# Convolution, causal multi-head attention and gated low-rank-expert feed-forward block

A Trainium2 kernel in raw Bass, and a series of changes to it. Each change is traced through the code, then its result is given.

The kernel runs three phases, and in each of them every engine has one instruction stream ordered against the others by semaphore counts. The convolution takes 48 steps j, four per unit over 12 units u, in three sweeps that each put a different form of the eight weight chunks into `w`, a view of `attn.arena`. ACT writes the rounded HI part of inputs and weights, DVE subtracts it to form the LO part, and PE adds the products in the six PSUM banks of `acc`. ACT then evacuates each unit in three pieces of two banks and counts them on `evac`, which PE awaits before it writes those banks for the next unit. Before the first step PE runs 52 warm-up matmuls on `zeros`, the last 256 words of the arena, into `attn.banks[7]`.

## The inputs

The reference program's inputs, by name, type and shape:

~~~text
L0_attn_inputs: float32 [2, 2048, 1024]
L0_attn_conv_w: float32 [3, 1024, 768]
L0_attn_conv_b: float32 [768]
L0_attn_wq: float32 [256, 16, 64]
L0_attn_bq: float32 [16, 64]
L0_attn_wk: float32 [256, 16, 64]
L0_attn_bk: float32 [16, 64]
L0_attn_wv: float32 [256, 16, 64]
L0_attn_bv: float32 [16, 64]
L0_attn_wo: float32 [16, 64, 256]
L0_attn_bo: float32 [256]
L0_attn_proj_w: float32 [256, 1024]
L0_attn_proj_b: float32 [1024]
L0_ffn_W_base: float32 [1024, 1024]
L0_ffn_b_base: float32 [1024]
L0_ffn_W_gate: float32 [8, 1024]
L0_ffn_W_thr: float32 [1, 1024]
L0_ffn_b_thr: float32 [1]
L0_ffn_A: float32 [8, 16, 1024]
L0_ffn_B: float32 [8, 1024, 16]
~~~

## The kernel

This version passes the check below. Parts that the changes do not touch are left out, as marked.

~~~python
import math
from collections import namedtuple
from contextlib import ExitStack
import numpy as np
import concourse.bass as bass
from concourse import mybir
F32 = mybir.dt.float32
F32R = mybir.dt.float32r
ALU = mybir.AluOpType
ACT = mybir.ActivationFunctionType
AX_X = mybir.AxisListType.X
P = 128
BATCH, SEQ, DM = 2, 2048, 1024
TOK = BATCH * SEQ
STAGES = 4
TAPS = 3
WB = 256
HEADS, DH = 16, 64
HE = HEADS * DH
EXPERTS, RANK = 8, 16
ER = EXPERTS * RANK
ST = 512
NST = TOK // ST
ST_SEQ = SEQ // ST
BLK = ST // P
NBLK = TOK // P
CC = DM // P
CF = 3 * WB // P
KC = WB // P
HP = HEADS // 2
XS = 3
WCOLS = DM + ER + EXPERTS + 2
GATE0 = DM + ER
MAIN = 768
TAILW = WCOLS - MAIN
TAIL_PITCH = 512
TAIL_DM = DM - MAIN
BANKS = ((0, 384), (384, MAIN), (MAIN, WCOLS))
QUAD = 4
UT = 1024
UQ = UT // QUAD
NU = TOK // UT
CPG = 2
GRAN = CC // CPG
FP = CF // 2
CHUNK = 2 * 2 * CF * P
ARENA = CC * CHUNK
MASK_ROWS = P // QUAD
MASK_STORES = QUAD
SCRATCH = 20880
SMALL = 80992
SCORE_SMALL = 81152
Phase = namedtuple("Phase", "sync gpsimd scalar vector tensor")
LAST = BANKS[2][1] - BANKS[2][0]
EPS = 1e-5
SCORE_SCALE = 1.0 / 8.0
MASKED = -1e30
LOWEST = -3.0e38
MAX_THRESHOLD, SCALING = 1.0 / 8.0, 2.0
HI, LO = 0, 1
PASSES = ((HI, HI), (HI, LO), (LO, HI))
class AttentionStart:
    V, K, Q = (4, 6), (2, 4), (0, 2)
    WV, WK, WQ, WO = range(4)
    NW = KC * HE
    def __init__(self, ctx, nc):
        def sb(name, shape, dt):
            return ctx.enter_context(nc.sbuf_tensor(name, shape, dt))
        def sem(name):
            return ctx.enter_context(nc.semaphore(name))
        NW, TILE = self.NW, CF * ST
        self.banks = [ctx.enter_context(nc.psum_tensor(f"bank{chr(97 + i)}", [P, ST], F32)) for i in range(8)]
# ... lines 73 to 96 left out
    def at(self, name, shape, dt, offset):
        assert 0 <= offset and offset + 4 * math.prod(shape[1:]) <= 4 * SCRATCH, name
        return self.nc.alloc_sbuf_tensor_at(name, shape, dt, offset=self.base + offset)
def conv_phase(ctx, nc, xT, conv_w, conv_b, convT, attn, attn_w, q_bias, k_bias, v_bias, o_bias):
    SW = 3
    U = SW * NU
    J = GRAN * U
    ST_E = FP * NU
    n_of = [0, 1, 2, 3, 1, 2, 3, 0, 0, 1, 2, 3]
    CE_FIRST = (4, 28)
    M_COUNT = FP
    WR = 3
    KTAPS = CF * P
    def sweep_of(j):
        return j // (GRAN * NU)
    def ce_index(j):
        if CE_FIRST[0] <= j < GRAN * NU:
            return j - CE_FIRST[0]
        if CE_FIRST[1] <= j < 2 * GRAN * NU:
            return j - CE_FIRST[1] + GRAN * (NU - 1)
        return None
    def ce_source(j):
        n, g = n_of[j // GRAN], j % GRAN
        return GRAN * (n - 1) + g if n else GRAN * (NU - 1) + g
    def pieces(j):
        return [(u, p) for u in range(NU, U) for p in range(FP) if GRAN * u + 6 + p == j]
    def sem(name):
        return ctx.enter_context(nc.semaphore(name))
    w = attn.arena[:].rearrange("p (c i k n) -> p c i k n", c=CC, i=2, k=2)
    craw = attn.craw[:].rearrange("p f n -> p (f n)")
    T = attn.at("x_planes", [P, 2, 3, CPG, UQ], F32, 0)
    XR = CPG * QUAD * (UQ + 1)
    xraws = attn.at("x_raw", [P, 2, XR], F32, 62944)
    ybuf = attn.at("conv_y", [P, TAPS * KTAPS], F32, 53728)
    wraw = [a.rearrange("p (k n) -> p k n", k=TAPS)
            for a in (craw[:, 0:TAPS * KTAPS], attn.stages[:, 0:TAPS * KTAPS], ybuf[:])]
    lbuf = attn.at("conv_l", [P, 2 * QUAD * UQ], F32, 45536)
    xs = attn.at("x_split", [P, XS, 2, 2, CPG, UQ], F32R, 12768)
    mbuf = attn.at("conv_m", [P, 2, 2 * 2 * UQ], F32, 37344)
    mask4 = attn.at("mask_by_phase", [MASK_ROWS, QUAD, P], F32, 81440)
    bias = attn.at("conv_bias", [P, CF], F32, 80960)
    table = attn.at("table_load", [P, 2], F32, SCORE_SMALL + 256)[:]
    HALF = 2 * 2 * UQ
    xraw = [xraws[:, i, :].rearrange("p (c r n) -> p c r n", c=CPG, r=QUAD) for i in range(2)]
    ce = [lbuf[:, i * HALF:(i + 1) * HALF].rearrange("p (k c n) -> p k c n", k=2, c=CPG) for i in range(2)]
    def pair_view(a):
        return a.rearrange("p (f k n) -> p f k n", f=2, k=2)
    m = [pair_view(mbuf[:, i, :]) for i in range(2)] + [pair_view(attn.out[:].rearrange("p f n -> p (f n)"))]
    L = [lbuf[:].rearrange("p (i f k n) -> p i f k n", i=2, f=2, k=2),
         xraws[:, 1, 0:2 * HALF].rearrange("p (i f k n) -> p i f k n", i=2, f=2, k=2)]
    Y = [ybuf[:, 0:2 * HALF].rearrange("p (f n) -> p f n", f=2),
         xraws[:, 0, 0:2 * HALF].rearrange("p (f n) -> p f n", f=2)]
    ce_dram = nc.dram_tensor("ce_scratch", [GRAN * NU, P, 2, CPG, UQ], F32).ap()
    m_dram = nc.dram_tensor("m_scratch", [NU, FP, P, 2, 2, UQ], F32).ap()
    sd_dram = nc.dram_tensor("sd_scratch", [NU, FP, P, 2, 2, UQ], F32).ap()
    acc = [bank[:].rearrange("p (k n) -> p k n", k=2) for bank in attn.banks[0:CF]]
    bias_loaded = sem("conv_bias_loaded")
    w_loaded = [sem(f"conv_w_loaded{i}") for i in range(WR)]
    w_step, w_mix = sem("conv_w_summed"), sem("conv_w_mixed")
    w_hi, w_lo = sem("conv_w_hi"), sem("conv_w_lo")
    x_loaded = [sem(f"x_loaded{i}") for i in range(2)]
    t_loaded = [sem(f"planes_loaded{i}") for i in range(2)]
    x_step, x_mix, x_hi, x_lo = sem("x_step"), sem("x_mixed"), sem("x_hi"), sem("x_lo")
    x_used = sem("x_used")
    first_loaded, first_mix = sem("first_x_loaded"), sem("first_x_mixed")
    first_hi, first_lo = sem("first_x_hi"), sem("first_x_lo")
    first_w_loaded, first_w_hi, first_w_lo = sem("first_w_loaded"), sem("first_w_hi"), sem("first_w_lo")
    WARM = 52
    zeros, warm_ready = attn.arena[:, ARENA - UQ:ARENA], sem("warm_ready")
    FIRST_COLS = slice(0, CF * P // 2), slice(CF * P // 2, CF * P)
    ce_ready, ce_stored = sem("ce_ready"), [sem(f"ce_stored{i}") for i in range(2)]
    acc_done, m_free = sem("conv_acc_done"), sem("conv_m_free")
    m_stored = [sem(f"conv_m_stored{i}") for i in range(M_COUNT)]
    sd_stored = [sem(f"conv_sd_stored{i}") for i in range(M_COUNT)]
    l_loaded = [sem(f"conv_l_loaded{i}") for i in range(2)]
    fin_step = sem("conv_finish_step")
    evac, fin_done = attn.evac, attn.fin_done
    y_stored = attn.y_stored
    stored = attn.stored
    def sync(sp):
        def load_x(j):
            if j >= 2:
                sp.wait_ge(x_mix, j - 1)
                if ce_index(j - 2) is not None:
                    sp.wait_ge(ce_ready, ce_index(j - 2) + 1)
            sp.dma_start(xraw[j % 2], xT[n_of[j // GRAN], j % GRAN]).then_inc(x_loaded[j % 2], 16)
        def load_w(n):
            if n >= WR:
                sp.wait_ge(w_lo, n - WR + 1)
            if n < CC:
                sp.dma_start(wraw[n % WR][:, 0:TAPS:2, :],
                             conv_w[n % CC][:, 0:TAPS:2, :]).then_inc(w_loaded[n % WR], 16)
            else:
                sp.dma_start(wraw[n % WR], conv_w[n % CC]).then_inc(w_loaded[n % WR], 16)
        def load_first_w(h):
            sp.dma_start(wraw[0][:, 0:TAPS:2, FIRST_COLS[h]],
                         conv_w[0][:, 0:TAPS:2, FIRST_COLS[h]]).then_inc(first_w_loaded if h == 0 else w_loaded[0], 16)
        def store_ce(j):
            q = ce_index(j)
            sp.wait_ge(ce_ready, q + 1)
            sp.dma_start(ce_dram[q], ce[q % 2]).then_inc(ce_stored[q % 2], 16)
        def load_planes(j):
            q = ce_source(j)
            sp.wait_ge(x_lo, j - 1)
            sp.wait_ge(ce_stored[q % 2], 16 * (q // 2 + 1))
            sp.dma_start(T[:, j % 2, 0:3:2], ce_dram[q]).then_inc(t_loaded[j % 2], 16)
        def store_sd(u, p):
            e = FP * (u - NU) + p
            sp.wait_ge(fin_done, e + 1)
            sp.dma_start(sd_dram[n_of[u], p], m[p]).then_inc(sd_stored[p], 16)
        def load_l(u, p):
            e = FP * (u - 2 * NU) + p
            if e == 0:
                for i in range(2):
                    sp.wait_ge(ce_stored[i], 16 * GRAN * NU // 2)
                for i in range(M_COUNT):
                    sp.wait_ge(m_stored[i], 16 * NU)
# ... lines 214 to 226 left out
        def load_attn_w(n):
            if n > attn.WK:
                sp.wait_ge(attn.w_lo, n)
            sp.dma_start(attn.stage, attn_w[n]).then_inc(attn.stage_loaded, 16)
        def load_first_weights():
            sp.wait_ge(w_lo, SW * CC)
            sp.dma_start(craw[:, 0:attn.NW], attn_w[attn.WV]).then_inc(attn.wv_loaded, 16)
            load_attn_w(attn.WK)
        def load_first_tile():
            sp.wait_ge(attn.w_lo, attn.WV + 1)
            sp.wait_ge(y_stored[0], 64)
            sp.wait_ge(y_stored[1], 32)
# ... lines 239 to 241 left out
        def load_biases():
            for b, src in ((attn.bq, q_bias), (attn.bk, k_bias), (attn.bv, v_bias.partition_broadcast(P)),
                           (attn.bo, o_bias)):
                sp.dma_start(b[:], src).then_inc(attn.bias_loaded, 16)
        def store_masks():
            sp.wait_ge(attn.masks, MASK_STORES + 1)
            for r in range(MASK_STORES):
                sp.dma_start(attn.mask[r * MASK_ROWS:(r + 1) * MASK_ROWS, :], mask4[:, r, :]).then_inc(stored, 16)
        sp.dma_start(xraw[0][:, 0], xT[n_of[0], 0][:, 0]).then_inc(first_loaded, 16)
        load_first_w(0)
# ... lines 252 to 309 left out
    def gpsimd(pool):
        nc.gpsimd.memset(zeros.bitcast(F32), 0.0).then_inc(warm_ready, 1)
        nc.gpsimd.memset(table, 0.0).then_inc(attn.zeroed, 1)
        nc.gpsimd.memset(mask4[:], 0.0).then_inc(attn.zeroed, 1)
        nc.gpsimd.memset(attn.ident[:], 0.0).then_inc(attn.zeroed, 1)
        pool.wait_ge(attn.zeroed, 3)
        for r in range(QUAD):
            rows = mask4[:, r, :].rearrange("p (k n) -> p k n", k=QUAD)
            nc.gpsimd.affine_select(out=rows, in_=rows, compare_op=ALU.is_ge, fill=MASKED, base=r,
                                    pattern=[[-1, QUAD], [-QUAD, MASK_ROWS]],
                                    channel_multiplier=QUAD).then_inc(attn.masks, 1)
        nc.gpsimd.affine_select(out=attn.ident[:], in_=attn.ident[:], compare_op=ALU.not_equal, fill=1.0, base=0,
                                pattern=[[-1, P]], channel_multiplier=1).then_inc(attn.masks, 1)
    def scalar(act):
        def wait_used(j):
            u, g = j // GRAN, j % GRAN
            if g == GRAN - 1:
                act.wait_ge(acc_done, FP * (u + 1))
            else:
                act.wait_ge(x_used, (GRAN - 1) * u + g + 1)
        def split_x(j):
            act.wait_ge(x_mix, j + 1)
            if j >= XS:
                wait_used(j - XS)
            nc.scalar.activation(xs[:, j % XS, HI], T[:, j % 2, 0:2], ACT.Copy).then_inc(x_hi, 1)
        def split_weights(n):
            s, c = n // CC, n % CC
            if s == 0:
                act.wait_ge(w_loaded[n % WR], 16 * (n // WR + 1))
            else:
                act.wait_ge(w_mix, n - CC + 1)
                wait_used(GRAN * NU * s - GRAN + c // CPG)
            nc.scalar.activation(w[:, c, HI], wraw[n % WR][:, 0:TAPS:2, :], ACT.Copy).then_inc(w_hi, 1)
        def evacuate(u, pieces=range(FP)):
            s = u // NU
            for p in pieces:
                e = FP * u + p
                act.wait_ge(acc_done, e + 1)
                dst = m[p]
                if 0 < u <= NU:
                    act.wait_ge(m_stored[p], 16 * u)
                elif NU < u <= 2 * NU:
                    act.wait_ge(sd_stored[p], 16 * (u - NU))
                elif u > 2 * NU:
                    act.wait_ge(m_free, FP * (u - 2 * NU - 1) + p + 1)
                if e == ST_E:
                    act.wait_ge(bias_loaded, 16)
                for f in range(2):
                    bank = acc[2 * p + f]
                    if s == 0:
                        last = nc.scalar.activation(dst[:, f], bank[:], ACT.Copy)
                    elif s == 1:
                        nc.scalar.activation(dst[:, f, 0, :], bank[:, 0, :], ACT.Identity, scale=-1.0 / 6.0,
                                             bias=bias[:, 2 * p + f:2 * p + f + 1])
                        last = nc.scalar.activation(dst[:, f, 1, :], bank[:, 1, :], ACT.Copy, scale=-1.0 / 6.0)
                    else:
                        last = nc.scalar.activation(dst[:, f], bank[:], ACT.Copy, scale=1.0 / 24.0)
                last.then_inc(evac, 1)
                if s == 0:
                    act.wait_ge(evac, e + 1)
                    act.dma_start(m_dram[n_of[u], p], dst).then_inc(m_stored[p], 16)
        def split_attn(n, raw, loaded, count, after):
            act.wait_ge(loaded, count)
            wait_used(after - 1)
            nc.scalar.activation(attn.w[n][:, HI, :], raw, ACT.Copy).then_inc(attn.w_hi, 1)
        def split_first_x(c):
            act.wait_ge(first_mix if c == 0 else x_mix, 1)
            nc.scalar.activation(xs[:, 0, HI, :, c, :], T[:, 0, 0:2, c, :], ACT.Copy).then_inc(first_hi if c == 0 else x_hi, 1)
        def split_first_weights(h):
            act.wait_ge(first_w_loaded if h == 0 else w_loaded[0], 16)
            nc.scalar.activation(w[:, 0, HI, :, FIRST_COLS[h]], wraw[0][:, 0:TAPS:2, FIRST_COLS[h]],
                                 ACT.Copy).then_inc(first_w_hi if h == 0 else w_hi, 1)
        act.wait_ge(attn.zeroed, 1)
        nc.scalar.activation(table[:, 1:2], table[:, 0:1], ACT.Copy)
        split_first_x(0)
        split_first_weights(0)
        split_first_weights(1)
        split_weights(1)
        split_first_x(1)
        for j in range(1, J):
            if j < GRAN:
                split_weights(CPG * j)
            if j == GRAN + 1:
                evacuate(0, (0, 1))
            split_x(j)
            if j < GRAN:
                split_weights(CPG * j + 1)
            if j == GRAN + 1:
                evacuate(0, (2,))
            elif j > GRAN + 1 and j % GRAN == 1:
                evacuate(j // GRAN - 1)
            for s in range(1, SW):
                g = j - (GRAN * NU * s - 1)
                if 0 <= g < GRAN:
                    for n in range(CPG * g, CPG * g + CPG):
                        split_weights(CC * s + n)
        split_attn(attn.WV, craw[:, 0:attn.NW], attn.wv_loaded, 16, J - 3)
        split_attn(attn.WK, attn.stage, attn.stage_loaded, 16, J - 2)
        act.wait_ge(attn.c_loaded, 32)
        wait_used(J - 2)
        for a, b in (attn.V, attn.K, attn.Q):
            nc.scalar.activation(attn.cs[:, HI, a:b, :], attn.craw[:, a:b, :], ACT.Copy).then_inc(attn.c_hi, 1)
        evacuate(U - 1, (0, 1))
        split_attn(attn.WQ, attn.stage, attn.stage_loaded, 32, J - 1)
        evacuate(U - 1, (2,))
    def vector(dve):
        steps = {"x": 0, "w": 0, "f": 0}
        def step(op, kind, eng_sem):
            op.then_inc(eng_sem, 1)
            steps[kind] += 1
            return steps[kind]
        def stt(out, a, scalar, b, op0=ALU.mult, op1=ALU.add):
            return nc.vector.scalar_tensor_tensor(out=out, in0=a, scalar=scalar, in1=b, op0=op0, op1=op1)
        def mix(j):
            t, s = T[:, j % 2], sweep_of(j)
            if j >= 2:
                dve.wait_ge(x_lo, j - 1)
            if s == 2:
                dve.wait_ge(t_loaded[j % 2], 16 * ((j - 2 * GRAN * NU) // 2 + 1))
                first = step(stt(t[:, 1], t[:, 2], -2.0, t[:, 0]), "x", x_step)
                dve.wait_ge(x_step, first)
                stt(t[:, 0], t[:, 2], 2.0, t[:, 0]).then_inc(x_mix, 1)
                return
            dve.wait_ge(x_loaded[j % 2], 16 * (j // 2 + 1))
            src = xraw[j % 2]
            d = [src[:, :, r % QUAD, r // QUAD:r // QUAD + UQ] for r in range(6)]
            if s == 0:
                a = step(stt(t[:, 0], d[2], -5.0, d[4]), "x", x_step)
                b = step(stt(t[:, 1], d[3], -5.0, d[5]), "x", x_step)
            else:
                step(stt(t[:, 0], d[2], -4.0, d[4]), "x", x_step)
                a = b = step(stt(t[:, 2], d[1], -4.0, d[3]), "x", x_step)
            dve.wait_ge(x_step, a)
            if s == 0:
                stt(t[:, 0], t[:, 0], 0.25, d[0])
                dve.wait_ge(x_step, b)
                stt(t[:, 1], d[1], 4.0, t[:, 1]).then_inc(x_mix, 1)
            else:
                c = step(nc.vector.tensor_tensor(t[:, 1], t[:, 0], t[:, 2], ALU.subtract), "x", x_step)
                dve.wait_ge(x_step, c)
                nc.vector.tensor_tensor(t[:, 0], t[:, 0], t[:, 2], ALU.add).then_inc(x_mix, 1)
            q = ce_index(j)
            if q is not None:
                if q >= 2:
                    dve.wait_ge(ce_stored[q % 2], 16 * (q // 2))
                nc.vector.tensor_tensor(ce[q % 2][:, 0], d[4], d[2], ALU.subtract)
                nc.vector.tensor_tensor(ce[q % 2][:, 1], d[3], d[1], ALU.subtract).then_inc(ce_ready, 1)
        def split_x(j):
            dve.wait_ge(x_hi, j + 1)
            nc.vector.tensor_tensor(xs[:, j % XS, LO], T[:, j % 2, 0:2], xs[:, j % XS, HI].bitcast(F32),
                                    ALU.subtract).then_inc(x_lo, 1)
        def mix_weights(n):
            r = wraw[n % WR]
            dve.wait_ge(w_loaded[n % WR], 16 * (n // WR + 1))
            if n < 2 * CC:
                a = step(nc.vector.tensor_tensor(r[:, 2, :], r[:, 0, :], r[:, 2, :], ALU.add), "w", w_step)
                dve.wait_ge(w_step, a)
                b = step(nc.vector.tensor_tensor(r[:, 0, :], r[:, 2, :], r[:, 1, :], ALU.add), "w", w_step)
                dve.wait_ge(w_step, b)
                nc.vector.tensor_tensor(r[:, 2, :], r[:, 2, :], r[:, 1, :], ALU.subtract).then_inc(w_mix, 1)
            else:
                a = step(stt(r[:, 2, :], r[:, 2, :], 4.0, r[:, 0, :]), "w", w_step)
# ... lines 472 to 475 left out
        def split_weights(n):
            c = n % CC
            dve.wait_ge(w_hi, n + 1)
            nc.vector.tensor_tensor(w[:, c, LO], wraw[n % WR][:, 0:TAPS:2, :], w[:, c, HI].bitcast(F32),
                                    ALU.subtract).then_inc(w_lo, 1)
        def finish_first(u, p):
            e = FP * (u - NU) + p
# ... lines 483 to 487 left out
        def finish_second(u, p, halves=(0, 1)):
            e = FP * (u - 2 * NU) + p
            if 0 in halves:
                dve.wait_ge(evac, FP * u + p + 1)
                if e == 0:
                    dve.wait_ge(w_lo, SW * CC)
                elif e == 1:
                    dve.wait_ge(x_mix, 2 * GRAN * NU)
# ... lines 496 to 502 left out
            if 0 in halves:
                y2 = step(nc.vector.tensor_tensor(y[2], a[:, :, 0], a[:, :, 1], ALU.add), "f", fin_step)
                nc.vector.tensor_tensor(y[1], a[:, :, 0], a[:, :, 1], ALU.subtract).then_inc(m_free, 1)
                dve.wait_ge(l_loaded[e % 2], 32 * (e // 2 + 1))
                dve.wait_ge(fin_step, y2)
# ... lines 508 to 521 left out
        def split_attn(n, raw):
            dve.wait_ge(attn.w_hi, n + 1)
            nc.vector.tensor_tensor(attn.w[n][:, LO, :], raw, attn.w[n][:, HI, :].bitcast(F32),
                                    ALU.subtract).then_inc(attn.w_lo, 1)
        def change_weights(j):
            for s in range(1, SW):
# ... lines 528 to 545 left out
        def split_first_x(c):
            dve.wait_ge(first_hi if c == 0 else x_hi, 1)
            nc.vector.tensor_tensor(xs[:, 0, LO, :, c, :], T[:, 0, 0:2, c, :], xs[:, 0, HI, :, c, :].bitcast(F32),
                                    ALU.subtract).then_inc(first_lo if c == 0 else x_lo, 1)
        def split_first_weights(h):
            dve.wait_ge(first_w_hi if h == 0 else w_hi, 1)
            nc.vector.tensor_tensor(w[:, 0, LO, :, FIRST_COLS[h]], wraw[0][:, 0:TAPS:2, FIRST_COLS[h]],
                                    w[:, 0, HI, :, FIRST_COLS[h]].bitcast(F32),
                                    ALU.subtract).then_inc(first_w_lo if h == 0 else w_lo, 1)
        mix_first(0)
        split_first_x(0)
# ... lines 557 to 579 left out
        for n, (a, b) in enumerate((attn.V, attn.K, attn.Q)):
            dve.wait_ge(attn.c_hi, n + 1)
            nc.vector.tensor_tensor(attn.cs[:, LO, a:b, :], attn.craw[:, a:b, :],
                                    attn.cs[:, HI, a:b, :].bitcast(F32), ALU.subtract).then_inc(attn.c_lo, 1)
        finish_second(U - 1, 0, (0,))
        split_attn(attn.WQ, attn.stage)
        attn.finish_conv = finish_second
    def tensor(pe):
# ... lines 588 to 594 left out
            if c == CC - 1 and f % 2 == 1:
                last.then_inc(acc_done, 1)
            return last
        def wait_bank(u, f):
            if u > 0 and f % 2 == 0:
                pe.wait_ge(evac, FP * (u - 1) + f // 2 + 1)
        pe.wait_ge(warm_ready, 1)
        for _ in range(WARM):
            nc.tensor.matmul(attn.banks[7][:, 0:UQ], zeros[:, 0:P], zeros, start=True, stop=True)
        for u in range(U):
            for g in range(GRAN):
                j = GRAN * u + g
                chunks = range(CPG * g, CPG * g + CPG)
                if j > 0:
                    pe.wait_ge(x_lo, j + 1)
                if u % NU == 0 and g < GRAN - 1:
                    for c in chunks:
                        if j == 0:
                            pe.wait_ge(first_lo if c == 0 else x_lo, 1)
                        pe.wait_ge(first_w_lo if c == 0 and j == 0 else w_lo,
                                   1 if c == 0 and j == 0 else CC * (u // NU) + c + 1)
                        for f in range(CF):
                            if j == 0 and c == 0 and f == CF // 2:
                                pe.wait_ge(w_lo, 1)
                            if c == 0:
                                wait_bank(u, f)
                            last = products(j, c, f)
                else:
                    if u % NU == 0:
                        pe.wait_ge(w_lo, CC * (u // NU + 1))
                    for f in range(CF):
                        if g == 0:
# ... lines 627 to 632 left out
class FfnStart:
    LAST_TAILS = 2
    def __init__(self, ctx, nc, attn, proj_w, ffn_w, lora_b):
        def sem(name):
            return ctx.enter_context(nc.semaphore(name))
        def parts(a, n):
            return attn.arena[:, a:a + 2 * n].rearrange("p (i n) -> p i n", i=2)
# ... lines 640 to 692 left out
    LN_STEPS = 3
    def split_high(self, nc, n, scale=1.0):
        for dst, a, b in self.weights[n][1]:
            last = nc.scalar.activation(dst[:, HI, :], self.stage[n % STAGES][:, a:b], ACT.Copy, scale=scale)
        return last
# ... lines 698 to 734 left out
def attention_phase(ctx, nc, convT, attn, yT, ffn, x, y_blocks, proj_b):
    PAIRS = NST * HP
    def sem(name):
        return ctx.enter_context(nc.semaphore(name))
# ... lines 739 to 756 left out
    FIRST_KQ = {0: (attn.banks[7], attn.banks[0]), 1: attn.banks[2:4], 2: (attn.banks[5], attn.banks[4])}
    FIRST_V = (attn.banks[6], attn.banks[5], attn.banks[4], attn.banks[7])
    def rows(j):
        return slice(j * DH, (j + 1) * DH)
    def wqkv(n, part, kc, cols):
        return w[n][:, part, :].rearrange("p (k n) -> p k n", k=KC)[:, kc, cols]
    def wo(part, s, cols):
        return w[attn.WO][:, part, :].rearrange("p (k n) -> p k n", k=HP)[:, s, cols]
# ... lines 765 to 777 left out
    V, K, Q = attn.V, attn.K, attn.Q
    STEPS = HP // 2
    LAST_STEP = STEPS - 1
    def pair(t, s):
        return HP * t + s
    def exists(t, s):
        return not isinstance(t, int) or 0 <= pair(t, s) < PAIRS
    def tiles(eng, tile):
        tile(0)
        with eng.Fori(1, NST - 1) as t:
            tile(t)
        tile(NST - 1)
    def is_last(t):
        return isinstance(t, int) and t == NST - 1
    POOL_SHARE, AFTER_SCORES_SEEN, ROOT_AHEAD = (1, 2, 3, 4, 6, 7), 4, 6
    ffn.y_ready, ffn.Y_COUNT = y_ready, KC * NST
    first_res = ffn.xt[:, 0, :]
    def v_group(t, s):
        return pair(t, s) + BLK, s % BLK, slice(ST, 2 * ST) if s < BLK else slice(0, ST)
    def sync(sp):
# ... lines 798 to 802 left out
        def store(t):
            sp.wait_ge(y_ready, KC * t + KC)
            sp.dma_start(yT[t], y).then_inc(stored, 16)
# ... lines 806 to 818 left out
        for n, (src, _, cols) in enumerate(ffn.weights):
            if n == ffn.AFTER_V:
                store(NST - 2)
            if n >= STAGES:
                sp.wait_ge(ffn.w_lo[n - STAGES], 1)
            sp.dma_start(ffn.stage[n % STAGES][:, 0:cols], src).then_inc(ffn.w_loaded[n % STAGES], 16)
        store(NST - 1)
    def gpsimd(pool):
# ... lines 827 to 829 left out
        with pool.Fori(1, NST) as t:
            for n, (a, b) in ((0, V), (2, Q)):
                pool.wait_ge(c_hi, 3 * t + n + 1)
                pool.wait_ge(c_lo, 3 * t + n)
                nc.gpsimd.tensor_tensor(cs[:, LO, a:b, :], craw[:, a:b, :], cs[:, HI, a:b, :].bitcast(F32),
                                        ALU.subtract).then_inc(c_lo, 1)
        pool.wait_ge(ffn.pb_loaded, 16)
        for i in range(2):
            pool.wait_ge(ffn.x_loaded[i], 16)
            nc.gpsimd.tensor_tensor(ffn.xt[:, i, :], ffn.xt[:, i, :], ffn.pb[:], ALU.add).then_inc(ffn.xb_ready, 1)
        for n in POOL_SHARE:
# ... lines 841 to 844 left out
            pool.wait_ge(ffn.w_hi, n + 1)
            ffn.split_low(nc.gpsimd, n).then_inc(ffn.w_lo[n], 1)
    def scalar(act):
        def split(parts):
            for a, b in parts:
                nc.scalar.activation(cs[:, HI, a:b, :], craw[:, a:b, :], ACT.Copy).then_inc(c_hi, 1)
        def kq_out(g, s, first=False):
            bank_k, bank_q = FIRST_KQ[g] if first else (ps_k[s % 2], ps_q[s % 2])
            act.wait_ge(qk_done, 2 * g + 1)
            nc.scalar.activation(k[:, s % 2, :], bank_k[:], ACT.Identity, bias=bk[:, s:s + 1]).then_inc(k_ready, 1)
            act.wait_ge(qk_done, 2 * g + 2)
            nc.scalar.activation(q[:, s % 2, :], bank_q[:], ACT.Identity, bias=bq[:, s:s + 1]).then_inc(q_ready, 1)
        def exp(g, s):
            for h in range(2):
                act.wait_ge(ntop_ready, 2 * g + h + 1)
                for i in range(h * BLK, (h + 1) * BLK):
                    last = nc.scalar.activation(probs[:, s % 2, i, :], probs[:, s % 2, i, :], ACT.Exp,
                                                bias=ntop[:, s % 2, i:i + 1], scale=SCORE_SCALE,
                                                accum_out=total[:, s % 2, i:i + 1])
            last.then_inc(exps, 1)
        def probsT_out(g, s):
            act.wait_ge(t_done, 2 * g + 1)
            nc.scalar.activation(probsT[s % 2][:, 0, :], ps_t[s % 2][0][:], ACT.Copy).then_inc(t0_ready, 1)
        def heads_out(g, s):
            act.wait_ge(o_done, g + 1)
            nc.scalar.activation(oT[:, s % 2, HI, :], ps_o[s % 2][:], ACT.Copy).then_inc(o_hi, 1)
        def out(t):
            act.wait_ge(stored, 16 * (MASK_STORES + t))
            for m in range(KC):
                act.wait_ge(y_done, KC * t + m + 1)
                nc.scalar.activation(y[:, m, :], ps_y[m][:], ACT.Identity, bias=bo[:, m:m + 1]).then_inc(y_ready, 1)
        def split_ffn(n):
            act.wait_ge(ffn.w_loaded[n % STAGES], 16 * (n // STAGES + 1))
            if n >= ffn.AFTER_V:
                act.wait_ge(v_done, PAIRS)
            if n >= ffn.AFTER_QK:
                act.wait_ge(qk_done, 2 * PAIRS)
            if n >= ffn.AFTER_HEADS:
                act.wait_ge(o_done, PAIRS)
            if n >= ffn.AFTER_SCORES:
                act.wait_ge(s_done, 2 * PAIRS)
            ffn.split_high(nc, n, SCALING if n == 0 else 1.0).then_inc(ffn.w_hi, 1)
        def split_y():
            for i in range(2):
                act.wait_ge(ffn.y_loaded[i], 16)
                nc.scalar.activation(ffn.ys[:, i, HI, :, :], ffn.yr[:, i, :, :], ACT.Copy).then_inc(ffn.y_hi, 1)
# ... lines 891 to 910 left out
        def tile(t):
            for m in range(STEPS):
# ... lines 913 to 926 left out
                    act.wait_ge(c_loaded, 32 * (t + 2))
                    act.wait_ge(v_done, pair(t, BLK) + BLK)
                    split([V])
                if exists(t, s + 4):
                    kq_out(a + 4, (s + 4) % HP)
                exp(a + 3, (s + 3) % HP)
                if exists(t, s + 4):
                    kq_out(a + 5, (s + 5) % HP)
                if m == 1 and exists(t, HP):
                    act.wait_ge(qk_done, 2 * pair(t, HP))
                    split([K, Q])
                if isinstance(t, int) and t == 0 and m == LAST_STEP:
                    act.wait_ge(attn.fin_done, 2 * NU * FP)
                if is_last(t) and m == 0:
                    split_ffn(0)
                    split_y()
                if is_last(t) and m == 1:
                    split_ffn(1)
                    split_ffn(2)
        act.wait_ge(attn.bias_loaded, 64)
        kq_out(0, 0, True)
        kq_out(1, 1, True)
        exp(0, 0)
        exp(1, 1)
        kq_out(2, 2, True)
        kq_out(3, 3)
        act.wait_ge(attn.stage_loaded, 48)
        nc.scalar.activation(w[attn.WO][:, HI, :], attn.stage, ACT.Copy).then_inc(w_hi, 1)
        tiles(act, tile)
        out(NST - 1)
        ffn.split_rest = lambda: [split_ffn(n) for n in (8, 9, 10)]
    def vector(dve):
        def split_k(t):
            a, b = K
            dve.wait_ge(c_hi, 3 * t + 2)
            dve.wait_ge(c_lo, 3 * t + 1)
            nc.vector.tensor_tensor(cs[:, LO, a:b, :], craw[:, a:b, :], cs[:, HI, a:b, :].bitcast(F32),
                                    ALU.subtract).then_inc(c_lo, 1)
        def v_out(n, b, cols, bank):
            dve.wait_ge(v_done, n + 1)
            nc.vector.tensor_tensor(v[:, b, cols], bank[:], bv[:, cols], ALU.add).then_inc(v_ready, 1)
        def mask_max(g, s):
            for h in range(2):
                dve.wait_ge(s_done, 2 * g + h + 1)
                dve.sem_inc(scores_seen, 1)
                half = slice(h * BLK, (h + 1) * BLK)
# ... lines 973 to 988 left out
        def probsT_out(g, s):
            dve.wait_ge(t_done, 2 * g + 2)
            nc.vector.tensor_copy(probsT[s % 2][:, 1, :], ps_t[s % 2][1][:]).then_inc(t1_ready, 1)
        def heads_out(g, s):
            dve.wait_ge(o_hi, g + 1)
            nc.vector.tensor_tensor(oT[:, s % 2, LO, :], ps_o[s % 2][:], oT[:, s % 2, HI, :].bitcast(F32),
                                    ALU.subtract).then_inc(o_lo, 1)
        def split_ffn(n):
            dve.wait_ge(ffn.w_hi, n + 1)
            ffn.split_low(nc.vector, n).then_inc(ffn.w_lo[n], 1)
        def split_b():
            raw, hi, lo = ffn.stage[0][:, 0:DM], ffn.wb[:, HI, :].bitcast(F32), ffn.wb[:, LO, :]
            dve.wait_ge(ffn.w_hi, 1)
            nc.vector.scalar_tensor_tensor(out=lo, in0=raw, scalar=SCALING, in1=hi, op0=ALU.mult,
                                           op1=ALU.subtract).then_inc(ffn.w_lo[0], 1)
        def split_y():
            for i in range(2):
                dve.wait_ge(ffn.y_hi, i + 1)
                nc.vector.tensor_tensor(ffn.ys[:, i, LO, :, :], ffn.yr[:, i, :, :],
                                        ffn.ys[:, i, HI, :, :].bitcast(F32), ALU.subtract).then_inc(ffn.y_lo, 1)
        def split_wo():
            dve.wait_ge(w_hi, attn.WO + 1)
            nc.vector.tensor_tensor(w[attn.WO][:, LO, :], attn.stage, w[attn.WO][:, HI, :].bitcast(F32),
                                    ALU.subtract).then_inc(w_lo, 1)
        def last_steps(t):
            a, s = pair(t, HP - 4), HP - 4
# ... lines 1015 to 1073 left out
        split_ffn(5)
    def tensor(pe):
        def project_v(n, b, cols, bank):
            i = 0
# ... lines 1078 to 1083 left out
        def project(weight, part, out, s):
# ... lines 1085 to 1090 left out
            last.then_inc(qk_done, 1)
        def project_qk(g, s, t=None):
            for n, (weight, part, out) in enumerate(((attn.WK, K, ps_k[s % 2]), (attn.WQ, Q, ps_q[s % 2]))):
                pe.wait_ge(masked, 2 * (g - 2) + n + 1)
# ... lines 1095 to 1134 left out
        def project_block(i, h, bank):
            ffn.project_half(nc, i, i, h, bank)
# ... lines 1137 to 1173 left out
        def tile(t):
            for m in range(STEPS):
# ... lines 1176 to 1184 left out
                if is_last(t) and m == STEPS - 2:
                    pe.wait_ge(ffn.y_lo, 1)
                    for n in range(ffn.AFTER_V, ffn.AFTER_QK):
                        pe.wait_ge(ffn.w_lo[n], 1)
                    for h in range(2):
                        pe.wait_ge(masked, 2 * (a + 2) + h + 1)
                        project_block(0, h, attn.banks[h])
                if zero and m == 0:
                    pe.wait_ge(w_lo, attn.WO + 1)
                add_out(t, a, s, zero)
                add_out(t, a + 1, s + 1, zero)
        def last_step(t):
# ... lines 1197 to 1208 left out
            add_out(t, a + 1, s + 1, False)
        pe.wait_ge(w_lo, attn.WV + 1)
        pe.wait_ge(c_lo, 1)
        project_v(0, 0, slice(0, ST), FIRST_V[0])
        pe.wait_ge(w_lo, attn.WK + 1)
        pe.wait_ge(c_lo, 2)
        project(attn.WK, K, FIRST_KQ[0][0], 0)
        pe.wait_ge(w_lo, attn.WQ + 1)
        pe.wait_ge(c_lo, 3)
        pe.wait_ge(attn.evac, FP * (3 * NU - 1) + 1)
# ... lines 1219 to 1235 left out
def ffn_phase(ctx, nc, x, yT, attn, ffn, b_base, b_thr, out):
    def sem(name):
        return ctx.enter_context(nc.semaphore(name))
# ... lines 1239 to 1277 left out
    GATE_STEPS, FIRST_SLABS = 7, 5
# ... lines 1279 to 1286 left out
    def last(n, d):
        return n is not None and n + d >= NBLK
# ... lines 1289 to 1294 left out
        def store(i, par):
            sp.wait_ge(out_ready, i + 1)
            sp.dma_start(out[i], ot[:, par, :]).then_inc(stored[par], 16)
# ... lines 1298 to 1313 left out
    def gpsimd(pool):
        def add_proj_b(i, par):
            pool.wait_ge(x_loaded[par], 8 * (i - par) + 16)
            nc.gpsimd.tensor_tensor(xt[:, par, :], xt[:, par, :], pb[:], ALU.add).then_inc(xb_ready, 1)
# ... lines 1318 to 1334 left out
        pool.wait_ge(ffn.w_hi, 10)
        ffn.split_low(nc.gpsimd, 9).then_inc(ffn.w_lo[9], 1)
        windows(pool, window)
        ffn.inverse_root(nc, pool, NBLK - 1, 1)
    def scalar(act):
        def split_y(i, par):
            act.wait_ge(y_loaded[par], 8 * (i - par) + 16)
            act.wait_ge(proj_done, 2 * (i - 1))
            nc.scalar.activation(ys[:, par, HI, :, :], yr[:, par, :, :], ACT.Copy).then_inc(y_hi, 1)
# ... lines 1344 to 1349 left out
        def split_hT(i, par):
            act.wait_ge(hT_done, i + 1)
            nc.scalar.activation(hT[:, HI, :], ps_f[par][0][:, HT0:HT0 + P], ACT.Copy).then_inc(hT_hi, 1)
        def split_xT(i, par):
            for h in range(2):
                act.wait_ge(xT_done, 2 * i + h + 1)
                nc.scalar.activation(x1T[:, par, HI, 4 * h:4 * h + 4, :], ps_a[h][:], ACT.Copy).then_inc(xT_hi, 1)
# ... lines 1357 to 1371 left out
    def vector(dve):
        def first_norm(i, par, reuse, banks=ps_a, first=False):
            for h in range(2):
                ffn.add_half(nc, dve, i, par, h, banks[h], res[:, 0, :])
            if first:
                dve.wait_ge(ffn.w_hi, 9)
                ffn.split_low(nc.vector, 8).then_inc(ffn.w_lo[8], 1)
            dve.wait_ge(res1_ready, 2 * i + 2)
            if reuse:
# ... lines 1381 to 1383 left out
            if first:
                dve.wait_ge(ffn.w_hi, 11)
                ffn.split_low(nc.vector, 10).then_inc(ffn.w_lo[10], 1)
            ffn.ln_apply(nc, dve, i, 0, res[:, 0, :], x1[par][:], x1_ready)
        def second_sum(i, par):
# ... lines 1389 to 1398 left out
        def second_norm(i, par, reuse):
            if reuse:
                dve.wait_ge(stored[par], 8 * (i - par))
            ffn.ln_apply(nc, dve, i, 1, res[:, 1, :], ot[:, par, :], out_ready)
        def last_norm(i, par):
            k, src = 1, res[:, 1, :]
            step, first = ffn.ln_step[k], ffn.LN_STEPS * i
            def add_bank(n):
                a, b = BANKS[n][0], min(BANKS[n][1], DM)
                nc.vector.tensor_tensor(src[:, a:b], ps_f[par][n][:, 0:b - a], x1b[:, par, a:b],
                                        ALU.add).then_inc(res2_ready, 1)
# ... lines 1410 to 1421 left out
            for h in range(2):
                cols = slice(h * ST, (h + 1) * ST)
                nc.vector.tensor_scalar(ot[:, par, cols], src[:, cols], ffn.mv[:, k, 0:1], ffn.rstd[:, k:k + 1],
                                        ALU.subtract, ALU.mult).then_inc(last_ready, 1)
        def split_y(i, par):
            dve.wait_ge(y_hi, i + 1)
            nc.vector.tensor_tensor(ys[:, par, LO, :, :], yr[:, par, :, :], ys[:, par, HI, :, :].bitcast(F32),
                                    ALU.subtract).then_inc(y_lo, 1)
# ... lines 1430 to 1458 left out
        def split_hT(i, par):
            dve.wait_ge(hT_hi, i + 1)
            nc.vector.tensor_tensor(hT[:, LO, :], ps_f[par][0][:, HT0:HT0 + P], hT[:, HI, :].bitcast(F32),
                                    ALU.subtract).then_inc(hT_lo, 1)
# ... lines 1463 to 1510 left out
        def transpose_h(i, par):
            pe.wait_ge(hw_ready, i + 1)
            nc.tensor.matmul(ps_f[par][0][:, HT0:HT0 + P], hw[:], ident[:], is_transpose=True, start=False,
                             stop=True, skip_group_check=True).then_inc(hT_done, 1)
# ... lines 1515 to 1556 left out
def build(nc, ins, out):
    convT = nc.dram_tensor("convT_scratch", [NST, P, CF, ST], F32).ap()
    yT = nc.dram_tensor("yT_scratch", [P, KC, TOK], F32).ap()
# ... lines 1560 to 1570 left out
            def _(sp):
                conv.sync(sp)
                attention.sync(sp)
                forward.sync(sp)
            @block.gpsimd
            def _(pool):
                conv.gpsimd(pool)
                attention.gpsimd(pool)
                forward.gpsimd(pool)
            @block.scalar
            def _(act):
                conv.scalar(act)
                attention.scalar(act)
                forward.scalar(act)
            @block.vector
            def _(dve):
                conv.vector(dve)
                attention.vector(dve)
                forward.vector(dve)
            @block.tensor
            def _(pe):
                conv.tensor(pe)
                attention.tensor(pe)
                forward.tensor(pe)
class TileColumns:
    def __init__(self, ap, width):
        self.ap, self.width = ap, width
    def __getitem__(self, t):
        return self.ap[:, :, bass.ds(t * self.width, self.width)]
def kernel(**inputs):
# ... lines 1601 to 1609 left out
    def chunks(w):
        return w.reshape(-1, P, w.shape[-1]).transpose(1, 0, 2)
    def columns(b):
        return b.reshape(-1, P).T
# ... lines 1614 to 1636 left out
    ins = {k: nc.dram_tensor(f"in_{k}", v.shape, mybir.dt.from_np(v.dtype), kind="ExternalInput").ap() for k, v in arrays.items()}
    out = nc.dram_tensor("out", [NBLK, P, DM], F32, kind="ExternalOutput").ap()
# ... lines 1639 to 1643 left out
~~~

## The check

Each version is built for the chip and then run in the instruction-level simulator with its race detector on. The run must end, and the outputs must be finite and agree with the reference within bounds. A version can fail by a data race (a PSUM bank conflict among them), a semaphore race, a deadlock, NaN or inf, wrong values, a read of memory that it has not written, or a refusal by the build. The simulator fills memory that was never written with NaN and refuses most reads of bytes that still belong to an earlier tile.

## Change 1, to the kernel above

This one passes the check and is taken as given; later changes start from it.

~~~diff
--- before.py
+++ after.py
@@ -126,14 +126,14 @@
     craw = attn.craw[:].rearrange("p f n -> p (f n)")
     T = attn.at("x_planes", [P, 2, 3, CPG, UQ], F32, 0)
     XR = CPG * QUAD * (UQ + 1)
-    xraws = attn.at("x_raw", [P, 2, XR], F32, 62944)
-    ybuf = attn.at("conv_y", [P, TAPS * KTAPS], F32, 53728)
+    xraws = attn.at("x_raw", [P, 2, XR], F32, 62464)
+    ybuf = attn.at("conv_y", [P, TAPS * KTAPS], F32, 53248)
     wraw = [a.rearrange("p (k n) -> p k n", k=TAPS)
             for a in (craw[:, 0:TAPS * KTAPS], attn.stages[:, 0:TAPS * KTAPS], ybuf[:])]
-    lbuf = attn.at("conv_l", [P, 2 * QUAD * UQ], F32, 45536)
-    xs = attn.at("x_split", [P, XS, 2, 2, CPG, UQ], F32R, 12768)
-    mbuf = attn.at("conv_m", [P, 2, 2 * 2 * UQ], F32, 37344)
-    mask4 = attn.at("mask_by_phase", [MASK_ROWS, QUAD, P], F32, 81440)
+    lbuf = attn.at("conv_l", [P, 2 * QUAD * UQ], F32, 45056)
+    xs = attn.at("x_split", [P, XS, 2, 2, CPG, UQ], F32R, 12288)
+    mbuf = attn.at("conv_m", [P, 2, 2 * 2 * UQ], F32, 36864)
+    mask4 = attn.at("mask_by_phase", [MASK_ROWS, QUAD, P], F32, 78912)
     bias = attn.at("conv_bias", [P, CF], F32, 80960)
     table = attn.at("table_load", [P, 2], F32, SCORE_SMALL + 256)[:]
     HALF = 2 * 2 * UQ
@@ -161,7 +161,7 @@
     first_loaded, first_mix = sem("first_x_loaded"), sem("first_x_mixed")
     first_hi, first_lo = sem("first_x_hi"), sem("first_x_lo")
     first_w_loaded, first_w_hi, first_w_lo = sem("first_w_loaded"), sem("first_w_hi"), sem("first_w_lo")
-    WARM = 52
+    WARM, SHORT, SHORT_COLS = 52, 8, 64
     zeros, warm_ready = attn.arena[:, ARENA - UQ:ARENA], sem("warm_ready")
     FIRST_COLS = slice(0, CF * P // 2), slice(CF * P // 2, CF * P)
     ce_ready, ce_stored = sem("ce_ready"), [sem(f"ce_stored{i}") for i in range(2)]
@@ -607,6 +607,11 @@
                 chunks = range(CPG * g, CPG * g + CPG)
                 if j > 0:
                     pe.wait_ge(x_lo, j + 1)
+                if j == 1:
+                    pe.wait_ge(w_lo, CPG + 1)
+                    for _ in range(SHORT):
+                        nc.tensor.matmul(attn.banks[7][:, 0:SHORT_COLS], w[:, 0, HI, 0, 0:P],
+                                         w[:, 0, HI, 0, 0:SHORT_COLS], start=True, stop=True)
                 if u % NU == 0 and g < GRAN - 1:
                     for c in chunks:
                         if j == 0:
~~~

## Change 2, on top of change 1

~~~diff
--- before.py
+++ after.py
@@ -610,8 +610,8 @@
                 if j == 1:
                     pe.wait_ge(w_lo, CPG + 1)
                     for _ in range(SHORT):
-                        nc.tensor.matmul(attn.banks[7][:, 0:SHORT_COLS], w[:, 0, HI, 0, 0:P],
-                                         w[:, 0, HI, 0, 0:SHORT_COLS], start=True, stop=True)
+                        nc.tensor.matmul(attn.banks[7][:, 0:SHORT_COLS], zeros[:, 0:P], zeros[:, 0:SHORT_COLS],
+                                         start=True, stop=True)
                 if u % NU == 0 and g < GRAN - 1:
                     for c in chunks:
                         if j == 0:
~~~

The change makes the short matmuls at j == 1 read zeros for both operands in place of slices of w chunk 0. Two things are to be checked: whether the DVE write of w[:, 7, LO], which shares arena bytes with zeros, is ordered after these reads, and whether zeros still holds its memset values when PE passes the wait on w_lo at CPG + 1.

`zeros` is `attn.arena[:, ARENA - UQ:ARENA]`, words 24320 to 24575. Chunk 7 of `w` starts at 7 × 3072 = 21504 and its LO half at 23040, so `w[:, 7, LO]` ends in those same words. DVE writes it in `split_weights(7)` behind `dve.wait_ge(w_hi, n + 1)`, a count of 8. ACT gives the eighth `w_hi` in its pass j = 3, after `split_x(3)`, where `wait_used(0)` asks for `x_used` at 1. Matmuls complete in program order (the Trainium skill, "TensorE: Matmul & The Clock Gate"), so that count covers the warm-up and the products of j == 0. The eight short matmuls follow those products, so this chain does not order the DVE write after their reads.

The memset itself is ordered by `pe.wait_ge(warm_ready, 1)`. The wait on `w_lo` for CPG + 1 = 3 is only a lower bound: once `x_used` is 1, DVE may go on to chunk 7 while PE has yet to read. The sums land in `attn.banks[7]`, outside `acc`, yet the write of the arena races with PE's reads.

Verdict: it fails with a data race.

Result: the version failed with a data race.

~~~text
RaceCondition: Single-core race (core 0)
WRITE(weights) without proper synchronization with prior op READ(weights) which is PE instruction #132, but this WRITE is only synchronized with PE instructions through #124.
Prior Instruction I-4483 :  PE Matmult out=[dt.float32@bankh_set:[[512, 128], [1, 64]]] in=[dt.float32r@weights_set+24320:[[24576, 128], [1, 64]], dt.float32r@weights_set+24320:[[24576, 128], [1, 128]]] start_tensor_calc=True stop_tensor_calc=True tile_size=(128, 128) tile_position=(0, 0) 
Current Instruction I-2109 : DVE TensorTensor wait:S[conv_w_hi]>=8 out=[dt.float32r@weights_set+23040:[[24576, 128], [1, 1536]]] in=[dt.float32@weight_stage_set:[[2324, 128], [1536, 2], [1, 768]], dt.float32@weights_set+21504:[[24576, 128], [1, 1536]]] op=AluOpType.subtract  update:S[conv_w_lo]++1
~~~

## Change 3, on top of change 1

~~~diff
--- before.py
+++ after.py
@@ -394,9 +394,7 @@
             split_x(j)
             if j < GRAN:
                 split_weights(CPG * j + 1)
-            if j == GRAN + 1:
-                evacuate(0, (2,))
-            elif j > GRAN + 1 and j % GRAN == 1:
+            if j >= GRAN + 1 and j % GRAN == 1:
                 evacuate(j // GRAN - 1)
             for s in range(1, SW):
                 g = j - (GRAN * NU * s - 1)
@@ -409,9 +407,8 @@
         wait_used(J - 2)
         for a, b in (attn.V, attn.K, attn.Q):
             nc.scalar.activation(attn.cs[:, HI, a:b, :], attn.craw[:, a:b, :], ACT.Copy).then_inc(attn.c_hi, 1)
-        evacuate(U - 1, (0, 1))
         split_attn(attn.WQ, attn.stage, attn.stage_loaded, 32, J - 1)
-        evacuate(U - 1, (2,))
+        evacuate(U - 1)
     def vector(dve):
         steps = {"x": 0, "w": 0, "f": 0}
         def step(op, kind, eng_sem):
@@ -439,6 +436,12 @@
             else:
                 step(stt(t[:, 0], d[2], -4.0, d[4]), "x", x_step)
                 a = b = step(stt(t[:, 2], d[1], -4.0, d[3]), "x", x_step)
+            q = ce_index(j)
+            if q is not None:
+                if q >= 2:
+                    dve.wait_ge(ce_stored[q % 2], 16 * (q // 2))
+                nc.vector.tensor_tensor(ce[q % 2][:, 0], d[4], d[2], ALU.subtract)
+                nc.vector.tensor_tensor(ce[q % 2][:, 1], d[3], d[1], ALU.subtract).then_inc(ce_ready, 1)
             dve.wait_ge(x_step, a)
             if s == 0:
                 stt(t[:, 0], t[:, 0], 0.25, d[0])
@@ -448,12 +451,6 @@
                 c = step(nc.vector.tensor_tensor(t[:, 1], t[:, 0], t[:, 2], ALU.subtract), "x", x_step)
                 dve.wait_ge(x_step, c)
                 nc.vector.tensor_tensor(t[:, 0], t[:, 0], t[:, 2], ALU.add).then_inc(x_mix, 1)
-            q = ce_index(j)
-            if q is not None:
-                if q >= 2:
-                    dve.wait_ge(ce_stored[q % 2], 16 * (q // 2))
-                nc.vector.tensor_tensor(ce[q % 2][:, 0], d[4], d[2], ALU.subtract)
-                nc.vector.tensor_tensor(ce[q % 2][:, 1], d[3], d[1], ALU.subtract).then_inc(ce_ready, 1)
         def split_x(j):
             dve.wait_ge(x_hi, j + 1)
             nc.vector.tensor_tensor(xs[:, j % XS, LO], T[:, j % 2, 0:2], xs[:, j % XS, HI].bitcast(F32),
~~~

The change edits the piece lists and placement of evacuate calls for the first and last units and moves the ce block in mix ahead of the wait on x_step. Two things are to be checked: whether each piece of each unit is evacuated once, keeping evac and m_stored in step, and whether the ce_stored wait in mix can be met before x_mix is incremented.

ACT's loop keeps `evacuate(0, (0, 1))` under `if j == GRAN + 1:`, ahead of `split_x(j)`. At j = 5 the new test `if j >= GRAN + 1 and j % GRAN == 1:` also holds, and `j // GRAN - 1` is 0, so `evacuate(0)` runs pieces 0, 1 and 2. The first call has raised `evac` to 2, while `wait_bank(1, 0)` asks for 1, so PE may already write unit 1 into `acc[0]`. The second read of `acc[0]` waits for `acc_done` at 1, and ACT has seen 2, both from unit 0. PE's write and ACT's read of one bank are unordered, a collision by the Trainium skill's "PSUM — Partial Sum Buffer". The same activation then overwrites `m[0]` while its unawaited store may be reading it, but the bank is read first. Unit 11's pieces still run once each.

In `mix`, the `ce_stored` wait needs the store of q - 2, and `store_ce` needs `ce_ready` at q - 1, raised by an earlier `mix`. `load_x(j + 2)`, which awaits `x_mix` at j + 1, also awaits `ce_ready` at q + 1, behind that wait in either order. The double evacuation is the fault.

Verdict: it fails with a data race.

Result: the version failed with a data race.

~~~text
PsumBankConflict: PSUM bank conflict (core 0): Activation READ(banka) and the earlier PE WRITE(banka) both use PSUM bank 0, partitions 0-31, and nothing orders them: the earlier instruction is PE instruction #360 and engine Activation is only synchronized with PE instructions through #324. Two engines may not access one 2048-byte PSUM bank within the same 32-partition quadrant at the same time, reads included and whether or not their bytes overlap (here partitions 0-127 on PE and 0-127 on Activation): the bank is one single-ported RAM per partition and the hardware does not arbitrate. On trn2 the NEFF runs to completion and NRT reports TRAINIUM_NC_ERROR_TYPE_PSUM_COLLISION (NRT_EXEC_COMPLETED_WITH_ERR, code 1004), a colliding read can return corrupted data and a colliding Activation or DVE write is mostly dropped; measured for every pairing of a PE write, an Activation read or write and a DVE read or write in one block, clean across quadrants and across banks. Order the two with a semaphore wait, or put them on different banks. (neuron-cc's scheduler fences such pairs, in a pass concourse does not run; Tile serializes the accesses to each PSUM bank.)
[cut]
~~~

## Change 4, on top of change 1

~~~diff
--- before.py
+++ after.py
@@ -161,7 +161,7 @@
     first_loaded, first_mix = sem("first_x_loaded"), sem("first_x_mixed")
     first_hi, first_lo = sem("first_x_hi"), sem("first_x_lo")
     first_w_loaded, first_w_hi, first_w_lo = sem("first_w_loaded"), sem("first_w_hi"), sem("first_w_lo")
-    WARM, SHORT, SHORT_COLS = 52, 8, 64
+    WARM = 52
     zeros, warm_ready = attn.arena[:, ARENA - UQ:ARENA], sem("warm_ready")
     FIRST_COLS = slice(0, CF * P // 2), slice(CF * P // 2, CF * P)
     ce_ready, ce_stored = sem("ce_ready"), [sem(f"ce_stored{i}") for i in range(2)]
@@ -607,11 +607,6 @@
                 chunks = range(CPG * g, CPG * g + CPG)
                 if j > 0:
                     pe.wait_ge(x_lo, j + 1)
-                if j == 1:
-                    pe.wait_ge(w_lo, CPG + 1)
-                    for _ in range(SHORT):
-                        nc.tensor.matmul(attn.banks[7][:, 0:SHORT_COLS], w[:, 0, HI, 0, 0:P],
-                                         w[:, 0, HI, 0, 0:SHORT_COLS], start=True, stop=True)
                 if u % NU == 0 and g < GRAN - 1:
                     for c in chunks:
                         if j == 0:
~~~

The change removes the eight short matmuls at j == 1, their wait on w_lo at CPG + 1, and the two constants they used. Two things are to be checked: whether the remaining w_lo waits in the chunk loop cover every chunk of w that the products of j == 1 read, and whether no later use of attn.banks[7] relies on what the removed matmuls left there.

At j == 1, `u % NU` is 0 and g is 1, so PE takes the per-chunk branch for chunks 2 and 3. `CC * (u // NU) + c + 1` gives waits of 3 and 4 on `w_lo`, each ahead of its chunk's products. Chunk 0 gives one `w_lo` through `split_first_weights` at h == 1, and each `split_weights(n)` gives one more after DVE has waited for `w_hi` at n + 1, which covers ACT's HI part. The removed wait asked for CPG + 1 = 3, the count that chunk 2 still asks for, and only the removed reads of chunk 0 stood between the two waits.

The 52 warm-up matmuls write zeros to `attn.banks[7][:, 0:UQ]` with `start=True`. By the Trainium skill's "PSUM — Partial Sum Buffer", this clears the whole bank's written-bits and sets those of columns 0 to 255. The removed matmuls put weight products into columns 0 to 63. Without them, the next group there, such as `project(attn.WK, K, FIRST_KQ[0][0], 0)`, adds onto 0, or overwrites where the bit is clear or its own `start=True` clears it; both give the plain product. `kq_out` reads the bank behind `qk_done`, so nothing from the removed matmuls is needed.

Verdict: it passes the check.

Result: the version passed the check.
